# A change to a kernel

A Trainium2 kernel in raw Bass. Each change is traced through the code before it is run; then its result is given, and at the end why.

## The inputs

From the reference program:

~~~python
kernel_name = 'mk_adj_resnorm_d2_adj_r2_a21315'
_drawn_inputs = setup_inputs
def setup_inputs(seed: int=0):
    np.random.seed(seed)
    _w = jnp.asarray
    def _rec_inputs():
        import jax
        import jax.numpy as jnp
        _gk = jax.random.key(seed)
        x = -0.000929 + 1 * jax.random.normal(jax.random.fold_in(_gk, 1), (4096, 128), jnp.float32)
        _a = jax.random.bernoulli(jax.random.fold_in(_gk, 2), 0.000976562, (4096, 4096))
        _af = _a.astype(jnp.float32)
        adj = _af
        return (x, adj)
    x, adj = _rec_inputs()
    def _L0_gnn_setup():
        import jax, jax.numpy as jnp
        import numpy as np
        N, D = (4096, 128)
        EDGE_PROB = 0.005
        COS_EPS = 1e-08
        key = jax.random.key(seed)
        kx, ka = jax.random.split(key)
        x = jax.random.normal(kx, (N, D), dtype=jnp.float32)
        adj = (jax.random.uniform(ka, (N, N)) < EDGE_PROB).astype(jnp.float32)
        return {'t': jnp.float32(0.0), 'x': x, 'adj': adj, 'alpha': jnp.float32(0.5), 'beta': jnp.float32(1.0)}
    _L0_gnn_all = _L0_gnn_setup()
    _L0_gnn_in = {k: v for k, v in _L0_gnn_all.items() if k in ('t', 'alpha', 'beta')}
    del _L0_gnn_all
    def _L1_gnn_setup():
        import jax, jax.numpy as jnp
        import numpy as np
        N = 8192
        IN_DIM = 128
        OUT_DIM = 128
        key = jax.random.key(seed)
        k1, k2, k3 = jax.random.split(key, 3)
        X = jax.random.normal(k1, (N, IN_DIM), dtype=jnp.float32)
        adjm = jax.random.uniform(k2, (N, N), dtype=jnp.float32)
        stdv = float(np.sqrt(2.0 / (IN_DIM + OUT_DIM)))
        weights = jax.random.uniform(k3, (IN_DIM, OUT_DIM), dtype=jnp.float32, minval=-stdv, maxval=stdv)
        return {'X': X, 'adjm': adjm, 'weights': weights}
    _L1_gnn_all = _L1_gnn_setup()
    _L1_gnn_in = {k: v for k, v in _L1_gnn_all.items() if k in ('weights',)}
    del _L1_gnn_all
    return {'x': x, 'adj': adj, 'L0_gnn_t': _L0_gnn_in['t'], 'L0_gnn_alpha': _L0_gnn_in['alpha'], 'L0_gnn_beta': _L0_gnn_in['beta'], 'L1_gnn_weights': _L1_gnn_in['weights']}
def setup_inputs(seed=0):
    import zlib
    import numpy as np
    out = dict(_drawn_inputs(seed))
    spreads = {}
    factors = {}
    for name, (base, spread) in spreads.items():
        noise = np.random.default_rng([zlib.crc32(name.encode()), seed]).standard_normal(out[name].shape)
        drawn = base * np.exp(spread * noise) if base else spread * noise
        out[name] = jnp.asarray(drawn.astype(out[name].dtype))
    for name, factor in factors.items():
        out[name] = (out[name] * factor).astype(out[name].dtype)
    return out
~~~

## The kernel

This version passes the check below. Parts that the changes do not touch are left out, as marked.

~~~python
from contextlib import ExitStack
import concourse.bass as bass
from concourse import mybir
ALU = mybir.AluOpType
ACT = mybir.ActivationFunctionType
AX = mybir.AxisListType
F32 = mybir.dt.float32
F16 = mybir.dt.float16
F8 = mybir.dt.float8e4
U8 = mybir.dt.uint8
U32 = mybir.dt.uint32
I32 = mybir.dt.int32
P = 128
K = 4
BANK = 512
BYTE_ONE = 64
BYTE_F8 = 2.0
XN_SCALE = 64.0
# ... lines 19 to 23 left out
LOWEST = -3.0e38
def two_layer_gnn(nc, x, adj, alpha, beta, weights, out):
    N, D = x.shape
    R = N // P
    B = R // K
    CH = 1024
    C = N // CH
    TC = CH // P
    H = N // BANK
    TH = BANK // P
    LAG = 3
    G = 4
    assert D == P and C == 4 and H == 8 and R == 32 and B == 8
    with ExitStack() as ctx:
        def sb(name, shape, dt):
            return ctx.enter_context(nc.sbuf_tensor(name, shape, dt))
        def psum(name, shape, dt):
# ... lines 41 to 71 stand in the diff
        rpow2 = col[:, 20:22]
        std = col[:, 22:24]
        sign_beta, top = c(24), c(25)
        table_loads = [c(26), c(27), c(28)]
        rstd = sb("rstd", [P, 2], F32)
        ps_s = psum("ps_s", [P, 2, BANK], F32)
        ps_e = psum("ps_e", [P, 4, BANK], F32)
        ps_acc = psum("ps_acc", [P, BANK], F32)
        ps_at = psum("ps_at", [P, BANK], F32)
        x_loaded = [sem(f"x_loaded{q}") for q in range(C)]
# ... lines 82 to 89 stand in the diff
        norms2_done = sem("norms2_done")
# ... lines 91 to 93 left out
        xn_done = [sem(f"xn_done{q}") for q in range(C)]
# ... lines 95 to 100 left out
        top_done = sem("top_done")
# ... lines 102 to 108 left out
        x_scaled = sem("x_scaled")
        x_hi = sem("x_hi")
        x_lo = sem("x_lo")
        u_init = sem("u_init")
        cast_done = sem("cast_done")
        pack_step = sem("pack_step")
        packed_done = sem("packed_done")
        adj_turned = sem("adj_turned")
        adj_stored = sem("adj_stored")
        s_done = sem("s_done")
        scores_done = sem("scores_done")
        max_done = sem("max_done")
        exp_done = sem("exp_done")
        e_turned = sem("e_turned")
        e_hi = sem("e_hi")
        e_lo = sem("e_lo")
# ... lines 125 to 128 left out
        deg_done = sem("deg_done")
        deg_root = sem("deg_root")
# ... lines 131 to 133 left out
        y_lo = sem("y_lo")
        staged = sem("staged")
# ... lines 136 to 152 left out
        x_v = x.rearrange("(b p k) d -> p b (k d)", p=P, k=K)
# ... lines 154 to 209 stand in the diff
                sp.wait_ge(out_done, b * K + K)
                sp.dma_start(out_v[b], u_b[:, b, :]).then_inc(out_stored, 16)
            for part, r in ((slice(0, 3 * D), R - 1), (slice(3 * D, 4 * D), R)):
                sp.wait_ge(out_done, r)
                sp.dma_start(out_v[B - 1, :, part], u_b[:, B - 1, part]).then_inc(out_stored, 16)
            sp.wait_ge(out_stored, 16 * (B + 1))
        @block.gpsimd
        def _(pool):
            nc.gpsimd.memset(ones2, 1.0)
            nc.gpsimd.memset(ident[:, :], 0.0).then_inc(ident_zero, 1)
            pool.wait_ge(ident_zero, 1)
            nc.gpsimd.affine_select(out=ident[:, :], in_=ident[:, :], compare_op=ALU.not_equal, fill=1.0, base=0,
                                    pattern=[[-1, P]], channel_multiplier=1).then_inc(ident_done, 1)
# ... lines 223 to 229 stand in the diff
                if not first:
                    pool.wait_ge(s_done, r * H - H)
                nc.gpsimd.tensor_tensor(xn_signed[:, q, :, :], xn_parts[:, :, bass.ds(r * P, P)],
                                        sign_beta.unsqueeze(2).to_broadcast([P, 2, P]), ALU.mult).then_inc(signed, 1)
# ... lines 234 to 247 stand in the diff
            pool.wait_ge(sign_done, 1)
            pool.wait_ge(xnt_lo, 1)
            sign_block(0, 0, first=True)
# ... lines 251 to 301 stand in the diff
                act.wait_ge(norms2_done, q + 1)
                nc.scalar.activation(norm[:, q * TC:(q + 1) * TC], norm[:, q * TC:(q + 1) * TC], ACT.Sqrt,
                                     scale=1.0 / (XN_SCALE * XN_SCALE)).then_inc(root_done, 1)
# ... lines 305 to 312 stand in the diff
            squares(0)
# ... lines 314 to 321 left out
            for g in range(H):
                act.wait_ge(xnt_turned, g + 1)
                nc.scalar.activation(xn_parts[:, 0, g * BANK:(g + 1) * BANK], ps_e[:, g % 4, :],
                                     ACT.Copy).then_inc(xnt_hi, 1)
                if g % 2 == 1:
                    cast((g // 2 + 1) // C, (g // 2 + 1) // C, (g // 2 + 1) % C, first=True)
            act.wait_ge(small_loaded, 32)
# ... lines 329 to 381 stand in the diff
            def turned_out(r, n):
                act.wait_ge(x1_done, r + 1)
                nc.scalar.activation(u[:, r, :], x1_now[:, n, :], ACT.Copy).then_inc(x1_kept, 1)
                act.wait_ge(x1_turned, r + 1)
                nc.scalar.activation(x1t[:, n % 2, :], ps_s[:, n % 2, 0:P], ACT.Copy).then_inc(x1t_done, 1)
            def xw_high(r, n):
                act.wait_ge(xw_done, r + 1)
                nc.scalar.activation(x_parts[:, r, 0:D], xw_ps[n % 2][:, 0:P], ACT.Copy,
                                     scale=w_up).then_inc(xw_hi, 1)
            def step(r, n, lag):
                if lag >= 5:
                    xw_high(r - 5, (n + 3) % G)
                if lag >= 4:
                    turned_out(r - 4, n)
                root(r, n % 2, 0)
# ... lines 397 to 418 left out
        def _(dve):
# ... lines 420 to 427 left out
            link(nc.vector.tensor_scalar(sign_beta, beta_c, 0.0, 2.0, ALU.is_ge, ALU.mult))
            link(nc.vector.tensor_scalar(sign_beta, sign_beta, -1.0, None, ALU.add))
            nc.vector.tensor_scalar(abs_beta, beta_c, sign_beta, None, ALU.mult).then_inc(sign_done, 1)
            def norms2(q):
# ... lines 432 to 438 stand in the diff
            def rnorm(q):
                dve.wait_ge(root_done, q + 1)
                nc.vector.reciprocal(norm_r[:, q * TC:(q + 1) * TC], norm[:, q * TC:(q + 1) * TC]).then_inc(rnorm_done, 1)
# ... lines 442 to 448 stand in the diff
                dve.wait_ge(xnt_hi, g + 1)
                nc.vector.tensor_tensor(xn_parts[:, 1, g * BANK:(g + 1) * BANK], ps_e[:, g % 4, :],
                                        xn_parts[:, 0, g * BANK:(g + 1) * BANK], ALU.subtract).then_inc(xnt_lo, 1)
# ... lines 452 to 475 left out
            link(nc.vector.tensor_scalar(pow2, ps_at[:, 2 * P:2 * P + 2], 1e-30, 1e30, ALU.max, ALU.min))
            link(nc.vector.tensor_scalar(pow2.bitcast(I32), pow2.bitcast(I32), 0x7F800000, None, ALU.bitwise_and))
            link(nc.vector.reciprocal(rpow2, pow2))
            nc.vector.tensor_scalar(x_up, rpow2[:, 0:1], X_SCALE / XN_SCALE, None, ALU.mult).then_inc(scales_done, 1)
# ... lines 480 to 508 stand in the diff
                                               eT_parts[:, h % 4, 0, :], ALU.mult, ALU.subtract).then_inc(e_lo, 1)
            def attn_add(r):
                dve.wait_ge(attn_part, r * H + H)
                dve.wait_ge(total_done, 3 * r + 3)
                nc.vector.scalar_tensor_tensor(u[:, r, :], ps_acc[:, 0:D], gain, u[:, r, :],
                                               ALU.mult, ALU.add).then_inc(u_half, 1)
# ... lines 515 to 524 stand in the diff
                else:
                    dve.wait_ge(total_done, 3 * r + 2)
                    ins = nc.vector.tensor_scalar(gain, r_total, attn_scale, None, ALU.mult)
# ... lines 528 to 534 stand in the diff
            nc.vector.tensor_scalar(u_scale, pow2[:, 0:1], sigma, -XN_SCALE / X_SCALE,
                                    ALU.mult, ALU.mult).then_inc(sigma_done, 1)
            link(nc.vector.tensor_scalar(w_up, rpow2[:, 1:2], W_SCALE, None, ALU.mult))
            link(nc.vector.tensor_scalar(w_down, pow2[:, 1:2], 1.0 / (W_SCALE * BYTE_F8), None, ALU.mult))
# ... lines 539 to 549 stand in the diff
                        nc.vector.tensor_scalar(dis[:, :], dis[:, :], 1.0 / BYTE_ONE, 1.0,
                                                ALU.mult, ALU.max).then_inc(deg_done, 1)
                    if degrees and h == 4:
                        dve.wait_ge(deg_root, 1)
# ... lines 554 to 602 stand in the diff
                dve.wait_ge(bn_done, r + (base + 1))
                nc.vector.bn_aggr(mv[:, q, :], stats[:, :]).wait_op(sign_done, 1, "sem-ge").then_inc(var_done, 1)
            def head0(r, n):
                nc.vector.scalar_tensor_tensor(u[:, r, :], ps_e[:, n, 0:D], dis_out[:, bass.ds(r, 1)], u[:, r, :],
# ... lines 607 to 619 left out
            def normalise(r, n, base, wait=True):
# ... lines 621 to 627 left out
                nc.vector.tensor_scalar(x1_now[:, n, :] if base == 0 else u[:, r, :], u[:, r, :],
                                        mean[q], rstd[:, q:q + 1], ALU.subtract,
                                        ALU.mult).then_inc(x1_done if base == 0 else out_done, 1)
            def xw_low(r, n):
# ... lines 632 to 655 stand in the diff
            dve.wait_ge(x1_kept, R)
# ... lines 657 to 673 stand in the diff
            pe.wait_ge(ident_done, 1)
# ... lines 675 to 678 left out
            for g in range(H):
                if g >= 4:
                    keep_busy(3)
                pe.wait_ge(xn_done[g // 2], 1)
                if g >= 4:
# ... lines 684 to 690 stand in the diff
                    pe.wait_ge(great_done, 1)
                    nc.tensor.transpose(ps_at[0:2, 0:P], great, ident[:, :]).then_inc(great_turned, 1)
                if g == 6:
# ... lines 694 to 707 stand in the diff
                    pe.wait_ge(xnt_lo, max(h + 1, 6) if h >= 2 else h + 1)
                if h == 0:
                    pe.wait_ge(signed, r + 1)
                if start and h in (4, 5):
                    pe.wait_ge(scores_done, h - 3)
                elif not start:
                    pe.wait_ge(scores_done, r * H + (h - 1))
                o = h * BANK
                for part, other in ((0, 0), (0, 1), (1, 0)):
# ... lines 717 to 730 stand in the diff
                pe.wait_ge(e_lo, r * H + (h + 1))
                if h == 0 and not start:
                    pe.wait_ge(attn_read, r)
                if start and h % 2 == 0:
                    pe.wait_ge(x_lo, h // 2 + 1)
                for n in range(TH):
                    t = TH * h + n
                    nc.tensor.matmul(ps_acc[:, 0:2 * D], eT_parts[:, h % 4, 0, n * P:(n + 1) * P], x_parts[:, t, :],
                                     start=(t == 0), stop=(t == R - 1), skip_group_check=True)
                    ins = nc.tensor.matmul(ps_acc[:, 0:D], eT_parts[:, h % 4, 1, n * P:(n + 1) * P],
                                           x_parts[:, t, 0:D], start=False, stop=(t == R - 1), skip_group_check=True)
# ... lines 742 to 765 stand in the diff
                row(r, 0)
# ... lines 767 to 773 stand in the diff
                                        start=(t == 0), stop=(t == R - 1))
            def turn_x1(r, n):
                pe.wait_ge(x1_done, r + 1)
                nc.tensor.transpose(ps_s[:, n % 2, 0:P], x1_now[:, n, :], ident[:, :]).then_inc(x1_turned, 1)
            def x1_w(r, n):
                pe.wait_ge(x1t_done, r + 1)
# ... lines 780 to 789 stand in the diff
                        turn_x1(r - G, n)
                ins.then_inc(rows_done, 1)
                if layer == 0:
                    x1_w(r - G, n)
            y_tiles = [y_parts[:, t, :, :] for t in range(R)]
# ... lines 795 to 804 stand in the diff
                for n in range(G):
                    whole_row(r + n, n, y_tiles, 0)
            def first_tiles(r, moments):
                for t in range(R - 2 * G):
# ... lines 809 to 823 stand in the diff
            last_tiles(0)
# ... lines 825 to 847 left out
~~~

## The check

Each version is built for the chip and then run in the instruction-level simulator with its race detector on. The run must end, and the outputs must be finite and agree with the reference within bounds. A version can fail by a data race, a semaphore race, a deadlock, NaN or inf, wrong values, a read of memory that it has not written, or a refusal by the build. The simulator fills memory that was never written with NaN and refuses most reads of bytes that still belong to an earlier tile.

## Change 1, to the kernel above

~~~diff
--- before.py
+++ after.py
@@ -41,31 +41,34 @@
             return ctx.enter_context(nc.psum_tensor(name, shape, dt))
         def sem(name):
             return ctx.enter_context(nc.semaphore(name))
-        adjT = sb("adjT", [P, R, B, P], U32)
-        land = sb("land", [P, 2, CH], F32)
+        packT = sb("packT", [P, R, CH // K], U32)
+        stage = sb("stage", [P, G, N // K], U32)
+        land = sb("land", [P, C, CH], F32)
+        x_keep = sb("x_keep", [P, R, D], F32)
         adj_bytes = sb("adj_bytes", [P, 2, N], U8)
         x_parts = sb("x_parts", [P, R, 2 * D], F16)
         xn_parts = sb("xn_parts", [P, 2, N], F16)
         xn_signed = sb("xn_signed", [P, 2, 2, P], F16)
-        scores = sb("scores", [P, N], F32)
+        scores = sb("scores", [P, 2, N], F32)
         u = sb("u", [P, R, D], F32)
         eT_parts = sb("eT_parts", [P, 4, 2, BANK], F16)
         ident = sb("ident", [P, P], F32)
-        col = sb("col", [P, 29], F32)
-        packed = sb("packed", [P, CH // K], U32)
+        col = sb("col", [P, 30], F32)
+        packed = sb("packed", [P, 2, CH // K], U32)
         norm = sb("norm", [P, R], F32)
         norm_r = sb("norm_r", [P, R], F32)
         deg = sb("deg", [P, C, R], F32)
         dis = sb("dis", [P, R], F32)
         dis_out = sb("dis_out", [P, R], F32)
-        cmax = sb("cmax", [P, H], F32)
-        csum = sb("csum", [P, C], F32)
+        cmax = sb("cmax", [P, 2, H], F32)
+        csum = sb("csum", [P, 2, C], F32)
         stats = sb("stats", [P, 6], F32)
         mv = sb("mv", [P, 2, 2], F32)
         def c(n):
             return col[:, n:n + 1]
         alpha_c, beta_c, e_alpha, sigma, u_scale, abs_beta = (c(n) for n in range(6))
-        neg_max, total, r_total, gain = (c(n) for n in range(6, 10))
+        neg_max = [c(6), c(29)]
+        total, r_total, gain = (c(n) for n in range(7, 10))
         attn_scale, x_up, dif_scale, w_up, w_down, eps_c = (c(n) for n in range(10, 16))
         great = col[:, 16:18]
         pow2 = col[:, 18:20]
@@ -82,8 +85,7 @@
         small_loaded = sem("small_loaded")
         eps_set = sem("eps_set")
         w_loaded = sem("w_loaded")
-        land_full = [sem("land_full0"), sem("land_full1")]
-        x_again = [sem(f"x_again{q}") for q in range(C)]
+        land_full = [sem(f"land_full{i}") for i in range(C)]
         ident_zero = sem("ident_zero")
         ident_done = sem("ident_done")
         squares_done = sem("squares_done")
@@ -154,56 +156,45 @@
         out_v = out.rearrange("(b p k) d -> b p (k d)", p=P, k=K)
         adj_v = adj.rearrange("(b p k) j -> b k p j", p=P, k=K)
         u_b = u[:, :, :].rearrange("p (b k) d -> p b (k d)", k=K)
-        x_again_at = ([land[:, q, :].rearrange("p (r d) -> p r d", d=D) for q in range(2)]
-                      + [adj_bytes[:, q, :].bitcast(F32).rearrange("p (r d) -> p r d", d=D) for q in range(2)])
+        x_b = x_keep[:, :, :].rearrange("p (b k) d -> p b (k d)", k=K)
         y_parts = xn_parts[:, :, :].rearrange("p a (r d) -> p r a d", d=D)
-        x1t = scores[:, 0:2 * P].rearrange("p (a d) -> p a d", d=P)
-        x1_now = scores[:, 2 * P:6 * P].rearrange("p (a d) -> p a d", d=P)
-        wts = scores[:, 6 * P:7 * P]
-        summed = scores[:, 7 * P:9 * P].rearrange("p (a d) -> p a d", d=P)
+        late = scores[:, 0, :]
+        x1t = late[:, 0:2 * P].rearrange("p (a d) -> p a d", d=P)
+        x1_now = late[:, 2 * P:6 * P].rearrange("p (a d) -> p a d", d=P)
+        wts = late[:, 6 * P:7 * P]
+        summed = late[:, 7 * P:9 * P].rearrange("p (a d) -> p a d", d=P)
+        early = scores[:, 1, :]
         xw_ps = [ps_acc, ps_at]
         wts_early = eT_parts[:, 0, 0, 0:2 * P].bitcast(F32)
         ones2 = eT_parts[0:2, 1, 1, 0:2 * P].bitcast(F32)
         mean = [mv[:, q, 0:1] for q in range(2)]
         var = [mv[:, q, 1:2] for q in range(2)]
         words = [adj_bytes[:, q, :].bitcast(U32).rearrange("p (i w) -> p i w", i=C) for q in range(2)]
-        packed_f = packed[:, :].bitcast(F32)
-        stage = [adj_bytes[:, q, :].bitcast(U32) for q in range(2)]
-        stage8 = [adj_bytes[:, q, :].bitcast(F8).rearrange("p (b i k) -> p b i k", b=B, k=K) for q in range(2)]
-        adjT8 = [adjT[:, r, :, :].rearrange("p b i -> p (b i)").bitcast(F8)
-                 .rearrange("p (b i k) -> p b i k", b=B, k=K) for r in range(G)]
-        adjT_rows = adjT[:, :, :, :].rearrange("p r b i -> p r (b i)")
+        packed_f = [packed[:, q, :].bitcast(F32) for q in range(2)]
+        stage8 = [stage[:, n, :].bitcast(F8).rearrange("p (b i k) -> p b i k", b=B, k=K) for n in range(G)]
         def score_bank(h, start):
             return ps_e[:, h - 2 if h < 4 else h - 4, :] if start and h % 4 >= 2 else ps_s[:, h % 2, :]
         block = ctx.enter_context(nc.Block())
         @block.sync
         def _(sp):
-            sp.dma_start(u_b[:, 0:2, :], x_v[:, 0:2, :]).then_inc(x_loaded[0], 16)
+            sp.dma_start(x_b[:, 0:2, :], x_v[:, 0:2, :]).then_inc(x_loaded[0], 16)
             sp.dma_start(alpha_c, alpha.rearrange("(a o) -> a o", o=1).to_broadcast([P, 1])).then_inc(small_loaded, 16)
             sp.dma_start(beta_c, beta.rearrange("(a o) -> a o", o=1).to_broadcast([P, 1])).then_inc(small_loaded, 16)
             for q in range(1, C):
-                sp.dma_start(u_b[:, 2 * q:2 * q + 2, :], x_v[:, 2 * q:2 * q + 2, :]).then_inc(x_loaded[q], 16)
+                sp.dma_start(x_b[:, 2 * q:2 * q + 2, :], x_v[:, 2 * q:2 * q + 2, :]).then_inc(x_loaded[q], 16)
             sp.dma_start(wts_early, weights).then_inc(w_loaded, 16)
             def land_piece(b, k, i):
-                sp.dma_start(land[:, i % 2, :], adj_v[b, k, :, i * CH:(i + 1) * CH]).then_inc(land_full[i % 2], 16)
+                sp.dma_start(land[:, i, :], adj_v[b, k, :, i * CH:(i + 1) * CH]).then_inc(land_full[i], 16)
             for k in range(K):
                 for i in range(C):
-                    if k * C + i >= 2:
-                        sp.wait_ge(cast_done, k * C + (i - 1))
+                    if k >= 1:
+                        sp.wait_ge(cast_done, (k - 1) * C + i + 1)
                     land_piece(0, k, i)
             with sp.Fori(1, B) as b:
                 for k in range(K):
                     for i in range(C):
-                        sp.wait_ge(cast_done, b * (K * C) + (k * C + i - 1))
+                        sp.wait_ge(cast_done, b * (K * C) + ((k - 1) * C + i + 1))
                         land_piece(b, k, i)
-            for q in range(C):
-                if q < 2:
-                    sp.wait_ge(cast_done, C * R - 1 + q)
-                else:
-                    sp.wait_ge(scores_done, (R - 3 + q) * H)
-                    sp.wait_ge(packed_done, R - 3 + q)
-                sp.dma_start(x_again_at[q].rearrange("p (b k) d -> p b (k d)", b=2),
-                             x_v[:, 2 * q:2 * q + 2, :]).then_inc(x_again[q], 16)
             sp.wait_ge(e_turned, R * H)
             sp.dma_start(wts, weights).then_inc(w_loaded, 16)
             with sp.Fori(0, B - 1) as b:
@@ -223,7 +214,7 @@
             def unit_rows(q):
                 pool.wait_ge(rnorm_done, q + 1)
                 nc.gpsimd.tensor_tensor(
-                    scores[:, q * CH:(q + 1) * CH].rearrange("p (r d) -> p r d", d=D), u[:, q * TC:(q + 1) * TC, :],
+                    early[:, q * CH:(q + 1) * CH].rearrange("p (r d) -> p r d", d=D), x_keep[:, q * TC:(q + 1) * TC, :],
                     norm_r[:, q * TC:(q + 1) * TC].unsqueeze(2).to_broadcast([P, TC, D]),
                     ALU.mult).then_inc(xn_done[q], 1)
             def sign_block(r, q, first=False):
@@ -234,14 +225,14 @@
             def pack(r, q, first=False):
                 pool.wait_ge(cast_done, r * C + C)
                 if not first:
-                    pool.wait_ge(adj_turned, r)
-                nc.gpsimd.tensor_tensor(packed[:, :], words[q][:, 0, :], words[q][:, 1, :],
+                    pool.wait_ge(adj_turned, r - 1)
+                nc.gpsimd.tensor_tensor(packed[:, q, :], words[q][:, 0, :], words[q][:, 1, :],
                                         ALU.add).then_inc(pack_step, 1)
                 pool.wait_ge(pack_step, 2 * r + 1)
-                nc.gpsimd.tensor_tensor(packed[:, :], packed[:, :], words[q][:, 2, :],
+                nc.gpsimd.tensor_tensor(packed[:, q, :], packed[:, q, :], words[q][:, 2, :],
                                         ALU.add).then_inc(pack_step, 1)
                 pool.wait_ge(pack_step, 2 * r + 2)
-                nc.gpsimd.tensor_tensor(packed[:, :], packed[:, :], words[q][:, 3, :],
+                nc.gpsimd.tensor_tensor(packed[:, q, :], packed[:, q, :], words[q][:, 3, :],
                                         ALU.add).then_inc(packed_done, 1)
             unit_rows(1)
             unit_rows(3)
@@ -251,51 +242,51 @@
             sign_block(1, 1, first=True)
             pool.wait_ge(scales_done, 1)
             for q in range(C):
-                x_q, x_both = u[:, q * TC:(q + 1) * TC, :], x_parts[:, q * TC:(q + 1) * TC, :]
-                pool.wait_ge(xn_done[q], 1)
-                nc.gpsimd.tensor_scalar(x_q, x_q, x_up, 1.0, ALU.mult, ALU.mult).then_inc(x_scaled, 1)
+                x_q, u_q = x_keep[:, q * TC:(q + 1) * TC, :], u[:, q * TC:(q + 1) * TC, :]
+                x_both = x_parts[:, q * TC:(q + 1) * TC, :]
+                nc.gpsimd.tensor_scalar(u_q, x_q, x_up, 1.0, ALU.mult, ALU.mult).then_inc(x_scaled, 1)
+                nc.gpsimd.tensor_scalar(x_both[:, :, 0:D], x_q, x_up, 1.0, ALU.mult, ALU.mult).then_inc(x_hi, 1)
                 pool.wait_ge(x_scaled, q + 1)
-                nc.gpsimd.tensor_scalar(x_both[:, :, 0:D], x_q, 1.0, 1.0, ALU.mult, ALU.mult).then_inc(x_hi, 1)
                 pool.wait_ge(x_hi, q + 1)
-                nc.gpsimd.tensor_tensor(x_both[:, :, D:2 * D], x_q, x_both[:, :, 0:D], ALU.subtract).then_inc(x_lo, 1)
+                nc.gpsimd.tensor_tensor(x_both[:, :, D:2 * D], u_q, x_both[:, :, 0:D], ALU.subtract).then_inc(x_lo, 1)
                 if q == 0:
                     pack(0, 0, first=True)
-            sign_block(2, 0)
-            pack(1, 1)
+                if q == 1:
+                    sign_block(2, 0)
+            pack(1, 1, first=True)
             pool.wait_ge(sigma_done, 1)
             for q in range(C):
                 pool.wait_ge(x_lo, q + 1)
                 v = u[:, q * TC:(q + 1) * TC, :].rearrange("p r d -> p (r d)")
                 nc.gpsimd.tensor_scalar(v, v, u_scale, 1.0, ALU.mult, ALU.mult).then_inc(u_init, 1)
             with pool.Fori(2, R - 3, 2) as r:
+                sign_block(r + 1, 1)
                 pack(r, 0)
-                sign_block(r + 1, 1)
+                sign_block(r + 2, 0)
                 pack(r + 1, 1)
-                sign_block(r + 2, 0)
+            sign_block(R - 1, 1)
             pack(R - 2, 0)
-            sign_block(R - 1, 1)
             pack(R - 1, 1)
             pool.wait_ge(dis_done, 1)
+            pool.wait_ge(s_done, R * H)
             for q in range(C):
-                pool.wait_ge(x_again[q], 16)
-                y_q = x_again_at[q]
+                y_q = x_keep[:, q * TC:(q + 1) * TC, :]
                 nc.gpsimd.tensor_tensor(y_q, y_q, norm_r[:, q * TC:(q + 1) * TC].unsqueeze(2).to_broadcast([P, TC, D]),
                                         ALU.mult).then_inc(y_done, 1)
                 pool.wait_ge(y_done, q + 1)
-                pool.wait_ge(s_done, (R - 1) * H + 2 * q + 2)
                 nc.gpsimd.tensor_scalar(y_parts[:, q * TC:(q + 1) * TC, 0, :], y_q, 1.0, 1.0,
                                         ALU.mult, ALU.mult).then_inc(y_hi, 1)
         @block.scalar
         def _(act):
             def squares(q):
                 act.wait_ge(x_loaded[q], 16)
-                nc.scalar.activation(scores[:, q * CH:(q + 1) * CH],
-                                     u[:, q * TC:(q + 1) * TC, :].rearrange("p r d -> p (r d)"),
+                nc.scalar.activation(early[:, q * CH:(q + 1) * CH],
+                                     x_keep[:, q * TC:(q + 1) * TC, :].rearrange("p r d -> p (r d)"),
                                      ACT.Square).then_inc(squares_done, 1)
             def block_squares(q):
                 act.wait_ge(x_loaded[q], 16)
                 for r in range(q * TC, (q + 1) * TC):
-                    ins = nc.scalar.activation(scores[:, r * P:(r + 1) * P], u[:, r, :], ACT.Square,
+                    ins = nc.scalar.activation(early[:, r * P:(r + 1) * P], x_keep[:, r, :], ACT.Square,
                                                accum_out=norm[:, r:r + 1])
                 ins.then_inc(squares_done, 1)
             def norm_root(q):
@@ -305,8 +296,8 @@
             def cast(r, q, i, first=False):
                 if not first:
                     act.wait_ge(packed_done, r - 1)
-                act.wait_ge(land_full[i % 2], r * 32 + 16 * (i // 2 + 1))
-                nc.scalar.activation(adj_bytes[:, q, i * CH:(i + 1) * CH], land[:, i % 2, :], ACT.Copy,
+                act.wait_ge(land_full[i], r * 16 + 16)
+                nc.scalar.activation(adj_bytes[:, q, i * CH:(i + 1) * CH], land[:, i, :], ACT.Copy,
                                      scale=float(BYTE_ONE >> i), accum_out=deg[:, i, bass.ds(r, 1)]).then_inc(cast_done, 1)
             act.wait_ge(eps_set, 1)
             nc.scalar.activation(table_loads[0], eps_c, ACT.Sqrt)
@@ -329,53 +320,50 @@
             nc.scalar.activation(e_alpha, alpha_c, ACT.Exp, scale=-1.0).then_inc(alpha_exp, 1)
             act.wait_ge(scales_done, 1)
             cast(1, 1, 1, first=True)
-            cast(1, 1, 2, first=True)
-            def exps(r, i):
+            def exps(r, q, i):
                 if i == 0:
                     act.wait_ge(max_done, r + 1)
-                nc.scalar.activation(scores[:, i * CH:(i + 1) * CH], scores[:, i * CH:(i + 1) * CH], ACT.Exp,
-                                     bias=neg_max, scale=abs_beta, accum_out=csum[:, i:i + 1]).then_inc(exp_done, 1)
-            def e_high(r, h, start):
+                piece = scores[:, q, i * CH:(i + 1) * CH]
+                nc.scalar.activation(piece, piece, ACT.Exp, bias=neg_max[q], scale=abs_beta,
+                                     accum_out=csum[:, q, i:i + 1]).then_inc(exp_done, 1)
+            def e_high(r, h, start=False):
                 act.wait_ge(e_turned, r * H + (h + 1))
                 if not (start and h < 4):
                     act.wait_ge(attn_part, r * H + (h - 3))
                 nc.scalar.activation(eT_parts[:, h % 4, 0, :], ps_e[:, h % 4, :], ACT.Copy,
                                      scale=E_SCALE).then_inc(e_hi, 1)
             def row(r, q, start=False):
-                casts = (4, 5, 6, 7) if start else (3, 4, 6, 7)
-                exps(r, 0)
-                exps(r, 1)
-                for h in range(H):
-                    if start and h == 2:
-                        cast(1, 1, 3, first=True)
+                for h in range(C):
                     e_high(r, h, start)
-                    if h == 1:
-                        exps(r, 2)
-                    if h == 2:
-                        exps(r, 3)
-                    if h in casts:
-                        cast(r + 2, q, casts.index(h))
-            def late_row(r, q):
-                exps(r, 0)
-                exps(r, 1)
-                for h in range(H):
-                    e_high(r, h, False)
-                    if h == 1:
-                        exps(r, 2)
-                    if h == 2:
-                        exps(r, 3)
-                    if r == R - 2 and h == 3:
-                        act.wait_ge(deg_done, 1)
-                        nc.scalar.activation(dis[:, :], dis[:, :], ACT.Sqrt).then_inc(deg_root, 1)
-                    if h == H - 2:
-                        nc.scalar.activation(table_loads[1 + q], eps_c, ACT.Sqrt if q else ACT.Exp)
+                    cast(r + 2, q, h)
+                for h in range(C, H):
+                    e_high(r, h, start)
+                    exps(r + 1, 1 - q, h - C)
+            exps(0, 0, 0)
+            cast(1, 1, 2, first=True)
+            exps(0, 0, 1)
+            exps(0, 0, 2)
+            cast(1, 1, 3, first=True)
+            exps(0, 0, 3)
             row(0, 0, start=True)
             row(1, 1)
             with act.Fori(2, R - 3, 2) as r:
                 row(r, 0)
                 row(r + 1, 1)
-            late_row(R - 2, 0)
-            late_row(R - 1, 1)
+            e_high(R - 2, 0)
+            e_high(R - 2, 1)
+            e_high(R - 2, 2)
+            act.wait_ge(deg_done, 1)
+            nc.scalar.activation(dis[:, :], dis[:, :], ACT.Sqrt).then_inc(deg_root, 1)
+            e_high(R - 2, 3)
+            nc.scalar.activation(table_loads[1], eps_c, ACT.Exp)
+            for h in range(C, H):
+                e_high(R - 2, h)
+                exps(R - 1, 1, h - C)
+            for h in range(H):
+                e_high(R - 1, h)
+                if h == 0:
+                    nc.scalar.activation(table_loads[2], eps_c, ACT.Sqrt)
             def root(r, q, base):
                 act.wait_ge(var_done, r + (base + 1))
                 nc.scalar.activation(std[:, q:q + 1], var[q], ACT.Sqrt, bias=eps_c).then_inc(std_done, 1)
@@ -432,7 +420,7 @@
                 dve.wait_ge(squares_done, q + 1)
                 if q < C - 1:
                     link(nc.vector.tensor_reduce(norm[:, q * TC:(q + 1) * TC],
-                                                 scores[:, q * CH:(q + 1) * CH].rearrange("p (r d) -> p r d", d=D),
+                                                 early[:, q * CH:(q + 1) * CH].rearrange("p (r d) -> p r d", d=D),
                                                  AX.X, ALU.add))
                 nc.vector.tensor_scalar(norm[:, q * TC:(q + 1) * TC], norm[:, q * TC:(q + 1) * TC],
                                         MIN_NORM * MIN_NORM, None, ALU.max).then_inc(norms2_done, 1)
@@ -442,7 +430,7 @@
             def unit_rows(q):
                 dve.wait_ge(rnorm_done, q + 1)
                 nc.vector.tensor_tensor(
-                    scores[:, q * CH:(q + 1) * CH].rearrange("p (r d) -> p r d", d=D), u[:, q * TC:(q + 1) * TC, :],
+                    early[:, q * CH:(q + 1) * CH].rearrange("p (r d) -> p r d", d=D), x_keep[:, q * TC:(q + 1) * TC, :],
                     norm_r[:, q * TC:(q + 1) * TC].unsqueeze(2).to_broadcast([P, TC, D]),
                     ALU.mult).then_inc(xn_done[q], 1)
             def xnt_low(g):
@@ -480,29 +468,26 @@
             dve.wait_ge(scales_done, 1)
             xnt_low(6)
             xnt_low(7)
-            def store_adj(r, i):
-                if i == 0:
-                    dve.wait_ge(adj_turned, r + 1)
-                nc.vector.tensor_scalar(adjT_rows[:, r, i * CH // K:(i + 1) * CH // K],
-                                        ps_at[:, 0:CH // K].bitcast(U32), i, BYTE_ONE * 0x01010101,
-                                        ALU.logical_shift_left, ALU.bitwise_and).then_inc(adj_stored, 1)
+            def store_adj(r):
+                dve.wait_ge(adj_turned, r + 1)
+                nc.vector.tensor_copy(packT[:, r, :], ps_at[:, 0:CH // K].bitcast(U32)).then_inc(adj_stored, 1)
             def mask(r, q, h, start=False):
                 dve.wait_ge(s_done, r * H + (h + 1))
                 if not start:
-                    dve.wait_ge(e_turned, r * H + (h + 1 - H))
+                    dve.wait_ge(e_turned, r * H + (h + 1 - 2 * H))
                 dve.wait_ge(cast_done, r * C + (h // 2 + 1))
                 o = h * BANK
                 nc.vector.tensor_tensor_reduce(
-                    scores[:, o:o + BANK].rearrange("p (k q) -> p k q", k=K),
-                    score_bank(h, start).rearrange("p (k q) -> p k q", k=K),
+                    scores[:, q, o:o + BANK].rearrange("p (k q) -> p k q", k=K),
+                    score_bank(h, r == 0 if start else False).rearrange("p (k q) -> p k q", k=K),
                     adj_bytes[:, q, o:o + BANK].rearrange("p (q k) -> p k q", k=K),
-                    1.0 / (XN_SCALE * XN_SCALE * (BYTE_ONE >> (h // 2))), LOWEST, ALU.mult, ALU.max, cmax[:, h:h + 1]
+                    1.0 / (XN_SCALE * XN_SCALE * (BYTE_ONE >> (h // 2))), LOWEST, ALU.mult, ALU.max, cmax[:, q, h:h + 1]
                 ).wait_op(sign_done, 1, "sem-ge").then_inc(scores_done, 1)
-            def row_max(r):
+            def row_max(r, q):
                 dve.wait_ge(scores_done, r * H + H)
-                nc.vector.tensor_reduce(top, cmax[:, :], AX.X, ALU.max, negate=True).then_inc(top_done, 1)
+                nc.vector.tensor_reduce(top, cmax[:, q, :], AX.X, ALU.max, negate=True).then_inc(top_done, 1)
                 dve.wait_ge(top_done, r + 1)
-                nc.vector.tensor_scalar(neg_max, top, abs_beta, None, ALU.mult).then_inc(max_done, 1)
+                nc.vector.tensor_scalar(neg_max[q], top, abs_beta, None, ALU.mult).then_inc(max_done, 1)
             def e_low(r, h):
                 dve.wait_ge(e_hi, r * H + (h + 1))
                 nc.vector.scalar_tensor_tensor(eT_parts[:, h % 4, 1, :], ps_e[:, h % 4, :], E_SCALE,
@@ -515,10 +500,10 @@
                 dve.wait_ge(u_half, r + 1)
                 nc.vector.scalar_tensor_tensor(u[:, r, :], ps_acc[:, D:2 * D], gain, u[:, r, :],
                                                ALU.mult, ALU.add).then_inc(attn_read, 1)
-            def total_step(r, n):
+            def total_step(r, q, n):
                 if n == 0:
                     dve.wait_ge(exp_done, r * C + C)
-                    ins = nc.vector.tensor_reduce(total, csum[:, :], AX.X, ALU.add)
+                    ins = nc.vector.tensor_reduce(total, csum[:, q, :], AX.X, ALU.add)
                 elif n == 1:
                     dve.wait_ge(total_done, 3 * r + 1)
                     ins = nc.vector.reciprocal(r_total, total)
@@ -528,7 +513,7 @@
                 ins.then_inc(total_done, 1)
             for h in range(H):
                 mask(0, 0, h, start=True)
-            row_max(0)
+            row_max(0, 0)
             dve.wait_ge(alpha_exp, 1)
             link(nc.vector.tensor_scalar(sigma, e_alpha, 1.0, None, ALU.add))
             link(nc.vector.reciprocal(sigma, sigma))
@@ -539,11 +524,11 @@
             link(nc.vector.tensor_scalar(dif_scale, pow2[:, 0:1], XN_SCALE / (X_SCALE * BYTE_F8), None, ALU.mult))
             link(nc.vector.tensor_scalar(attn_scale, pow2[:, 0:1], sigma, XN_SCALE / (X_SCALE * E_SCALE),
                                          ALU.mult, ALU.mult))
+            for h in range(C):
+                mask(1, 1, h, start=True)
             def row(r, q, start=False, second=False, degrees=False):
                 for h in range(H):
                     if degrees and h < C - 1:
-                        if h == 0:
-                            dve.wait_ge(cast_done, C * R)
                         link(nc.vector.scalar_tensor_tensor(dis[:, :], deg[:, h + 1, :], float(2 << h),
                                                             dis[:, :] if h else deg[:, 0, :], ALU.mult, ALU.add))
                     if degrees and h == 2:
@@ -554,49 +539,53 @@
                         link(nc.vector.reciprocal(dis[:, :], dis[:, :]))
                         nc.vector.tensor_scalar(norm_r[:, :], dis[:, :], x_up, None, ALU.mult).then_inc(dis_done, 1)
                         nc.vector.tensor_scalar(dis_out[:, :], dis[:, :], dif_scale, None, ALU.mult).then_inc(dis_done, 1)
-                    if h == 2 and not start:
+                    if h == 3 and not start:
                         if second:
                             dve.wait_ge(u_init, C)
                         attn_add(r - 1)
-                    mask(r + 1, 1 - q, h)
-                    if h == H - 1:
-                        row_max(r + 1)
+                    if h < C:
+                        mask(r + 1, 1 - q, h + C, start)
+                    elif not degrees:
+                        mask(r + 2, q, h - C)
+                    if h == C - 1:
+                        row_max(r + 1, 1 - q)
                     e_low(r, h)
-                    if h >= 4:
-                        store_adj(r, h - 4)
+                    if h == C:
+                        store_adj(r)
                     if h >= 5:
-                        total_step(r, h - 5)
-            def stage_block(r, q):
-                nc.vector.tensor_copy(stage[q], adjT_rows[:, r, :]).then_inc(staged, 1)
+                        total_step(r, q, h - 5)
+            def stage_block(k, r, n):
+                for i in range(C):
+                    nc.vector.tensor_scalar(stage[:, n, i * CH // K:(i + 1) * CH // K], packT[:, r, :], i,
+                                            BYTE_ONE * 0x01010101, ALU.logical_shift_left,
+                                            ALU.bitwise_and).then_inc(staged, 1)
             def y_low(q):
                 dve.wait_ge(y_hi, q + 1)
-                nc.vector.tensor_tensor(y_parts[:, q * TC:(q + 1) * TC, 1, :], x_again_at[q],
+                nc.vector.tensor_tensor(y_parts[:, q * TC:(q + 1) * TC, 1, :], x_keep[:, q * TC:(q + 1) * TC, :],
                                         y_parts[:, q * TC:(q + 1) * TC, 0, :], ALU.subtract).then_inc(y_lo, 1)
             row(0, 0, start=True)
             row(1, 1, second=True)
             with dve.Fori(2, R - 3, 2) as r:
                 row(r, 0)
                 row(r + 1, 1)
+            dve.wait_ge(cast_done, C * R)
             row(R - 2, 0, degrees=True)
-            y_low(0)
+            dve.wait_ge(adj_stored, R - 1)
             for h in range(H):
-                if h == 2:
+                if h == 3:
                     attn_add(R - 2)
-                if h == 3:
-                    y_low(1)
-                if h == 5:
-                    y_low(2)
                 e_low(R - 1, h)
-                if 4 <= h <= 6:
-                    total_step(R - 1, h - 4)
-            y_low(3)
+                if h < C:
+                    stage_block(h, h, h)
+                if h >= C:
+                    y_low(h - C)
+                if h == C:
+                    store_adj(R - 1)
+                if h >= 5:
+                    total_step(R - 1, 1, h - 5)
             attn_add(R - 1)
-            for i in range(C):
-                store_adj(R - 1, i)
-            dve.wait_ge(y_lo, C)
-            stage_block(G, 0)
-            stage_block(G + 1, 1)
             dve.wait_ge(dis_done, 2)
+            dve.wait_ge(adj_stored, R)
             def spread(r, q, base):
                 dve.wait_ge(relu_done if base else sums_read, r + 1)
                 nc.vector.bn_stats(stats[:, :], u[:, r, :]).wait_op(sign_done, 1, "sem-ge").then_inc(bn_done, 1)
@@ -632,24 +621,21 @@
                 dve.wait_ge(xw_hi, r + 1)
                 nc.vector.scalar_tensor_tensor(x_parts[:, r, D:2 * D], xw_ps[n % 2][:, 0:P], w_up,
                                                x_parts[:, r, 0:D], ALU.mult, ALU.subtract).then_inc(xw_lo, 1)
-            def step(r, n, lag, more=True):
+            def step(r, n, lag, ahead):
                 dve.wait_ge(rows_done, r + 1)
-                if lag >= G and more:
-                    stage_block(r + 2, n % 2)
+                stage_block(r + G, ahead, n)
                 head0(r, n)
                 if lag >= 5:
                     xw_low(r - 5, (n + 3) % G)
                 if lag >= 1:
                     normalise(r - 1, (n + 3) % G, 0, lag >= 5)
             for r in range(2 * G):
-                step(r, r % G, r)
+                step(r, r % G, r, r + G)
             with dve.Fori(2 * G, R - 2 * G + 1, G) as r:
                 for n in range(G):
-                    step(r + n, n, 5)
+                    step(r + n, n, 5, r + (n + G))
             for r in range(R - G, R):
-                step(r, r % G, 5, r + 2 < R)
-                if r + 2 >= R:
-                    stage_block(G + r + 2 - R, r % 2)
+                step(r, r % G, 5, r + G - R)
             normalise(R - 1, (R - 1) % G, 0)
             for r in range(R - 5, R):
                 xw_low(r, r % G)
@@ -657,17 +643,17 @@
             def last_step(r, n, more=True, stage_next=True):
                 dve.wait_ge(rows_done, r + (R + 1))
                 if stage_next:
-                    stage_block(r + 2, n % 2)
+                    stage_block(r + G, r + G, n)
                 head1(r, n)
                 if more:
                     normalise(r - 1, (n + 3) % G, R)
             for r in range(G):
-                last_step(r, r, r >= 1, False)
+                last_step(r, r, r >= 1)
             with dve.Fori(G, R - 2 * G + 1, G) as r:
                 for n in range(G):
                     last_step(r + n, n)
             for r in range(R - G, R):
-                last_step(r, r % G, True, r + 2 < R)
+                last_step(r, r % G, True, False)
             normalise(R - 1, (R - 1) % G, R)
         @block.tensor
         def _(pe):
@@ -684,7 +670,7 @@
                     pe.wait_ge(xnt_lo, g - 3)
                 for n in range(TH):
                     t = TH * g + n
-                    ins = nc.tensor.transpose(ps_e[:, g % 4, n * P:(n + 1) * P], scores[:, t * P:(t + 1) * P],
+                    ins = nc.tensor.transpose(ps_e[:, g % 4, n * P:(n + 1) * P], early[:, t * P:(t + 1) * P],
                                               ident[:, :])
                 ins.then_inc(xnt_turned, 1)
                 if g == 5:
@@ -694,14 +680,15 @@
                     pe.wait_ge(great_diag, 1)
                     nc.tensor.matmul(ps_at[:, 2 * P:2 * P + 2], ones2, pow2[0:2, :],
                                      start=True, stop=True).then_inc(great_spread, 1)
-            def turn_adj(r, first=False):
+            def turn_adj(r, q, first=False):
                 if first:
                     pe.wait_ge(scales_done, 1)
                 else:
-                    pe.wait_ge(adj_stored, r * C)
+                    pe.wait_ge(adj_stored, r)
                 pe.wait_ge(packed_done, r + 1)
                 for n in range(CH // K // P):
-                    ins = nc.tensor.transpose(ps_at[:, n * P:(n + 1) * P], packed_f[:, n * P:(n + 1) * P], ident[:, :])
+                    ins = nc.tensor.transpose(ps_at[:, n * P:(n + 1) * P], packed_f[q][:, n * P:(n + 1) * P],
+                                              ident[:, :])
                 ins.then_inc(adj_turned, 1)
             def cosines(r, q, h, start=False):
                 if start:
@@ -717,14 +704,14 @@
                     ins = nc.tensor.matmul(score_bank(h, start), xn_signed[:, q, part, :], xn_parts[:, other, o:o + BANK],
                                            start=(part == 0 and other == 0), stop=(part == 1))
                 ins.then_inc(s_done, 1)
-            def turn_e(r, h, start=False):
+            def turn_e(r, q, h, start=False):
                 if h % 2 == 0:
                     pe.wait_ge(exp_done, r * C + (h // 2 + 1))
                 if not (start and h < 4):
                     pe.wait_ge(e_lo, r * H + (h - 3))
                 for n in range(TH):
                     t = TH * h + n
-                    ins = nc.tensor.transpose(ps_e[:, h % 4, n * P:(n + 1) * P], scores[:, t * P:(t + 1) * P],
+                    ins = nc.tensor.transpose(ps_e[:, h % 4, n * P:(n + 1) * P], scores[:, q, t * P:(t + 1) * P],
                                               ident[:, :])
                 ins.then_inc(e_turned, 1)
             def attend(r, h, start=False):
@@ -742,24 +729,22 @@
                 ins.then_inc(attn_part, 1)
             def row(r, q, start=False, left=2):
                 for h in range(H):
-                    turn_e(r, h, start)
+                    turn_e(r, q, h, start)
                     if h == 2:
-                        turn_adj(r, start)
+                        turn_adj(r, q, start)
+                    if h < C and left >= 1:
+                        cosines(r + 1, 1 - q, h + C)
+                    elif h >= C and left >= 2:
+                        cosines(r + 2, q, h - C)
                     if h >= LAG:
                         attend(r, h - LAG, start)
-                    elif h == 1 and not start:
-                        attend(r - 1, H - 1)
-                    if left and 1 <= h < H - 1:
-                        cosines(r + 1, 1 - q, h + 1)
-                for h in range(H - LAG, H - 1):
-                    attend(r, h, start)
-                    if left > 1:
-                        cosines(r + 2, q, h - (H - LAG))
+                    elif not start:
+                        attend(r - 1, h + H - LAG)
             keep_busy(4)
             for h in range(H):
                 cosines(0, 0, h, start=True)
-            cosines(1, 1, 0)
-            cosines(1, 1, 1)
+            for h in range(C):
+                cosines(1, 1, h)
             row(0, 0, start=True)
             row(1, 1)
             with pe.Fori(2, R - 3, 2) as r:
@@ -767,7 +752,8 @@
                 row(r + 1, 1)
             row(R - 2, 0, left=1)
             row(R - 1, 1, left=0)
-            attend(R - 1, H - 1)
+            for h in range(H - LAG, H):
+                attend(R - 1, h)
             def add_tile(n, lhs, t, y):
                 b, k = t // K, t % K
                 return nc.tensor.matmul(ps_e[:, n, 0:2 * D], lhs[:, b, :, k], y[t],
@@ -780,10 +766,10 @@
                 pe.wait_ge(xw_lo, r + 1)
                 nc.tensor.matmul(xw_ps[n % 2][:, 0:P], x1t[:, n % 2, :], wts, start=True, stop=True).then_inc(xw_done, 1)
             def whole_row(r, n, y, layer):
-                pe.wait_ge(staged, r + (layer * (R - G) - G + 1))
+                pe.wait_ge(staged, r * C + (layer * R * C + C))
                 pe.wait_ge(sums_read, r + (layer * R + 1 - G))
                 for t in range(R):
-                    ins = add_tile(n, stage8[n % 2], t, y)
+                    ins = add_tile(n, stage8[n], t, y)
                     if t == 0:
                         ins.wait_op(ident_done, 1, "sem-ge")
                     if layer == 0 and t == R // 2:
@@ -795,10 +781,11 @@
             xw_tiles = [x_parts[:, t, :] for t in range(R)]
             pe.wait_ge(e_lo, R * H)
             for r in range(G):
+                pe.wait_ge(staged, r * C + C)
                 for t in range(R):
                     if r == 0 and t % TC == 0:
                         pe.wait_ge(y_lo, t // TC + 1)
-                    ins = add_tile(r, adjT8[r], t, y_tiles)
+                    ins = add_tile(r, stage8[r], t, y_tiles)
                 ins.then_inc(rows_done, 1)
             pe.wait_ge(w_loaded, 32)
             with pe.Fori(G, R - G + 1, G) as r:
@@ -809,15 +796,16 @@
                     if r == 0 and t == 0:
                         pe.wait_ge(xw_lo, R - 2 * G + 2)
                     if t == 0:
+                        pe.wait_ge(staged, (R + r) * C + C)
                         pe.wait_ge(sums_read, R - G + r + 1)
-                    add_tile(r, adjT8[r], t, xw_tiles)
+                    add_tile(r, stage8[r], t, xw_tiles)
                     if t in moments:
                         work, n = moments[t]
                         work(R - G + n, n)
             def last_tiles(r):
                 for t in range(R - 2 * G, R):
                     pe.wait_ge(xw_lo, t + 1 + 2)
-                    ins = add_tile(r, adjT8[r], t, xw_tiles)
+                    ins = add_tile(r, stage8[r], t, xw_tiles)
                 ins.then_inc(rows_done, 1)
             first_tiles(0, {2: (turn_x1, 0), 16: (x1_w, 0), 18: (turn_x1, 1)})
             first_tiles(1, {2: (x1_w, 1), 4: (turn_x1, 2), 11: (x1_w, 2), 13: (turn_x1, 3), 20: (x1_w, 3)})
~~~

### Trace

1. Hunks in order.
 - Allocation: `adjT` goes. `packT`, `stage`, `x_keep` appear. `land` has four slots. `scores`, `packed`, `cmax`, `csum` and `neg_max` are doubled. `col` grows to 30. `land_full` has four semaphores, and `x_again` goes.
 - Views: `late`, `early`, `stage8`, `packed_f[q]`.
 - SP: x lands in `x_keep`, with new `cast_done` waits.
 - Pool: `pack`, the x split, the sign order and the y tiles.
 - ACT: `cast`, `exps`, `row` and a written-out tail.
 - DVE: `store_adj`, `mask`, `row_max`, `total_step`, `row`, `stage_block`, `step`, `last_step`.
 - PE: `turn_adj`, `turn_e`, `row`, `whole_row`, `first_tiles`, `last_tiles`.

2. Space. `adjT` was 131072 bytes a partition. The main additions are packT 32768, stage 16384, 8192 more for land, x_keep 16384, 16384 more for scores, and 1024 for packed. The total shrinks, so there is no refusal here.

3. Is `u` read before it is written? x lands in `x_keep`; `squares`, `block_squares` and both `unit_rows` now read `x_keep`. The first write of `u` is `tensor_scalar(u_q, x_q, x_up, ...)`, covering all four q. `x_lo` waits `x_scaled` and `x_hi` at q+1, `u_init` waits `x_lo`, and the first `attn_add` waits `u_init, C`. The lines that make `great` are left out. The factor `X_SCALE / XN_SCALE` points to `norm` as its source, and those lines are not in the diff.

4. Landing. For row m, piece i, SP waits `cast_done` at (m-1)*4+i+1, which is the cast that last read `land[:, i]`. For b=1, k=0, i=0 this is 16-3 = 13, cast (3,0). Each `land_full[i]` has one DMA in flight, and `cast` waits 16r+16. No increment can stand in for another.

5. Is `adj_bytes[q]` overwritten too early? `cast(r+2, q, h)` waits `packed_done` r+1, so pack(r) has read the bytes. The masks of row r have read them too: ACT passed `exps(r)`, which waits `max_done` r+1, and `row_max` waits all eight `scores_done`. Casts cover rows 0 and 1 early, then 2 to 31, making 128.

6. Start-up on PE and DVE. `cosines(0,...)` fills ps_s and ps_e. Then `cosines(1,1,h)` for h=0..3 waits `scores_done` 7, 8, 9, 10. Bank ps_s[0] was last read by mask(0,4), count 5; ps_s[1] by mask(0,5), count 6; then by masks (1,0) and (1,1), counts 9 and 10. `mask(1,1,h,start=True)` picks `r == 0 if start else False`, hence ps_s, as PE does. It needs `cast_done` 5 and 6, met by cast(1,1,1), which ACT issues before `exps(0,0,0)`.

7. Does mask(1) overwrite `early` while it is in use? It writes scores[:,1], which held the unit rows. It waits `s_done` 9 or more. The Trainium skill's TensorE page says matmuls complete in program order, so the transposes out of `early` are finished by then.

8. Row 0 by hand.
 - PE: turn_e(0,0); cosines(1,4) needs 11; turn_e(0,1); cosines(1,5) needs 12; turn_e(0,2); turn_adj(0) needs `packed_done` 1; cosines(1,6) needs 13.
 - DVE row 0, h=0 does mask(1,4), count 13, with `cast_done` 7 from cast(1,1,2). Then e_low(0,0) needs e_high(0,0), which needs only e_turned 1.
 - PE h=3: cosines(1,7) needs 14, mask(1,5), after e_low(0,0).
 - PE h=4: turn_e needs e_lo 1; cosines(2,0) needs 15 and `signed` 3. Pool gives sign_block(2) after q=1, on `s_done` 8.
 - PE h=7: cosines(2,3) needs 18, mask(2,1), after e_low(0,4). That needs e_high(0,4), behind `attn_part` 1 from attend(0,0). store_adj(0) also precedes it, and adj_turned 1 is already given. Every wait points to earlier work.

9. Row r in the middle. PE h=5 wants mask(r+1,7), which DVE does after attn_add(r-1). That wants attend(r-1,7), which PE issues at h=2. attend(r,0) at h=3 wants `attn_read` r from the same attn_add, which needs no later PE work. ACT's exps(r+1,0) after e_high(r,4) wants row_max(r+1), at DVE h=3, ahead of e_low(r,4). No cycle appears.

10. Doubled buffers. mask(r+2,q,h) waits `e_turned` r*8+h+1, so its piece of scores[q] has been transposed. neg_max[q] and csum[q] return two rows later, after total_step has waited `exp_done` for the earlier row.

11. Pool's order is sign 3, pack 2, sign 4, pack 3, and so on. pack(r) waits `adj_turned` r-1, freeing `packed[q]` from row r-2. sign_block(r+2) waits `s_done` 8(r+1), so row r has left that half. Fori(2, 29, 2) ends at r=28: signs to 30, packs to 29, then sign 31, pack 30, pack 31. turn_adj(r) waits `adj_stored` r, so ps_at has been copied.

12. Is the U32 `tensor_copy` in store_adj exact? A packed word spans bits 3 to 30, beyond fp32's 24. The VectorE page states that arithmetic on integers is exact only below 2^24. It also recommends copying bf16 data reinterpreted as INT32, "Same bytes", which makes a same-dtype copy bit-preserving. The shift and AND in stage_block are bit operations and stay exact, and reading PSUM as uint32 at aligned starts is legal.

13. Layout. ps_at column n*128+j, partition p, holds word n*128+p of row j. Writing piece i at i*256 gives b = 2i+n, matching `stage8`'s (b i k). The mask 0x40404040 after shift i picks the bit 64>>i. Neighbouring-byte spill lands outside bit 6.

14. Staging counts. The row-31 loop stages 0..3 after `adj_stored` 31. Steps r=0..7 stage 4..11. Fori rows 8..27 stage 12..31. Rows 28..31 stage 0..3 again. Each follows `rows_done` r+1, so PE has left stage[n]. PE waits 4r+4, then 128+4r+4; after 128 increments the second pass begins with block 0. last_step stages 4..31, and its last four rows stage nothing. packT[31] is covered by `wait_ge(adj_stored, R)`.

15. The tail. ACT waits `deg_done` after e_high(30,2). DVE gives it at h=2 after e_low(30,1), and takes `deg_root` at h=4 after e_low(30,3), which follows the root. The y tiles wait `dis_done` and `s_done` 256 before xn_parts and x_keep are overwritten. y_low(0) at h=4 waits only on Pool. wts in scores[:,0] waits e_turned 256; row 30 was that half's last user. The first increments of `xw_lo` lie in omitted lines. x1_w(0) follows `staged` 20, which comes after attn_add(31) and store_adj(31), so ps_acc and ps_at are free.

16. Weighing. No fault was found. The riskiest new access is mask(r+2) writing the half of scores that row r is still being turned from; `dve.wait_ge(e_turned, r * H + (h + 1 - 2 * H))` closes it. The remaining doubt is the U32 copy and the omitted lines. The forecast is that the version will pass.

Verdict before the run: it passes the check (chance of passing: 87 in 100).

### Result

The version failed with a data race.

~~~text
RaceCondition: Single-core race (core 0)
READ(x_parts) without proper synchronization with prior op WRITE(x_parts) which is Pool instruction #27, but this READ is only synchronized with Pool instructions through #25.
Prior Instruction I-293 :  PL TensorScalarPtr out=[dt.float16@x_parts_set+6144:[[8192, 128], [256, 8], [1, 128]]] in=[dt.float32@x_keep_set+3072:[[4096, 128], [1, 1024]], dt.float32@col_set+11:[[30, 128], [1, 1]], 1] op0=AluOpType.mult reverse0=False op1=AluOpType.mult reverse1=False apply_transpose=False is_tensor_scalar_addr=False is_scalar_tensor_tensor=False is_tensor_tensor_scan=False negate_second_output=False  update:S[x_hi]++1
Current Instruction I-2743 :  PE Matmult wait:S[e_lo]>=7 out=[dt.float32@ps_acc_set:[[512, 128], [1, 256]]] in=[dt.float16@x_parts_set+6144:[[8192, 128], [1, 256]], dt.float16@eT_parts_set+2048:[[4096, 128], [1, 128]]] start_tensor_calc=False stop_tensor_calc=False tile_size=(128, 128) tile_position=(0, 0) 
Prior Instruction Traceback:
  File 
~~~

## Trying a fix

The message, cut at its traceback, sets a Pool write of `x_parts` at 6144 = 24*256, the `x_hi` write for q=3 (#27), against a PE matmul waiting `e_lo` >= 7: `attend(0, 6)`, tile 24. PE is ordered only through Pool #25, the q=2 `x_lo`; q=3 adds #26 to #28. `attend` asks for `x_lo` only under `if start and h % 2 == 0`. Row 0 now issues blocks 0 to 4 with `start`; the change's `attend(r - 1, h + H - LAG)` issues 5 to 7 from row 1 without it, so `x_lo` 4 is never awaited. PE needs that count before block 6. One wait between rows 0 and 1 supplies it, leaving the shared row code alone; blocks 5 and 7 need no other wait.

~~~diff
--- before.py
+++ after.py
@@ -747,4 +747,5 @@
                 cosines(1, 1, h)
             row(0, 0, start=True)
+            pe.wait_ge(x_lo, C)
             row(1, 1)
             with pe.Fori(2, R - 3, 2) as r:
~~~

`x_lo` reaches exactly C = 4, and its fourth increment follows the q=3 high and low writes, so every later `attend` is ordered. No deadlock should follow: before that increment Pool needs `cast_done` 4 for `pack(0, 0)` and `s_done` 8 for `sign_block(2, 0)`, nothing from PE's row 1. No space is added. The remaining risk is a second fault in the staging or tail that this race hid; the printed counts there agree. Chance of passing: 88 in 100.

The patched version passed the check.

The run confirms the cure: awaiting `x_lo` 4 before row 1 closes the race, and it hid no fault that the check reports; the patched version was not run on a chip. The order is slightly wider than needed, since `turn_e(1, 0)`, `cosines(2, 4)`, `attend(0, 5)`, `turn_e(1, 1)` and `cosines(2, 5)` now wait too. No part of the change is given up. Pool itself does await `x_lo` 4, before its last `u_init`; the wait that was missing is the one on PE before block 6 of row 0.

## Why change 1 failed

The Trainium skill's overview states that engines synchronize only through semaphores and that unsynced concurrent access to the same memory is a real hazard, so a late Pool could harm a chip too. In the passing kernel `for h in range(H - LAG, H - 1): attend(r, h, start)` ran row 0's block 6 with `start` True, so it waited; block 7, later in PE's order, was covered by the same wait.

The trace in hindsight. Step 8 is where it was lost. Its row 0 walk names `attend(0,0)` and closes with "Every wait points to earlier work", a test for deadlock that says nothing about a missing wait. No step listed which call runs blocks 5, 6 and 7 of row 0, or with which `start`. Step 3 followed `x_lo` into `u_init` but never to its PE consumer, so `x_parts` got no reader check. Step 9 places attend(r-1,7) at h=2, but only as a dependency of `attn_add`.

The printed lines sufficed: the diff shows both the removed loop and the new call, and `attend` is printed with its guard. Step 16 consequently ranked `scores` as the riskiest access. The counts of step 8 (11 to 15 and 18) and of step 15 (`staged` 20) hold.

To carry over. When a software-pipelined loop moves trailing calls into the next iteration, list each moved call with the flags it now gets, and check every wait that those flags guard against the first access it protected.
